# A change to a kernel

A Trainium2 kernel in Tile for eight cores. Each change is traced through the code before it is run; then its result is given, and at the end why.

## The inputs

From the reference program:

~~~python
kernel_name = 'mk_seq_preln_d1_jaxref_r4_e393f2'
~~~

The reference program's inputs, by name, type and shape, before any split over the cores:

~~~text
L0_attn_x: bfloat16 [32, 512, 256]
L0_attn_W_dq: bfloat16 [64, 256]
L0_attn_W_uq: bfloat16 [256, 64]
L0_attn_W_dkv: bfloat16 [64, 256]
L0_attn_W_uk: bfloat16 [256, 64]
L0_attn_W_uv: bfloat16 [256, 64]
L0_attn_W_o: bfloat16 [256, 256]
L0_ffn_weight: bfloat16 [256, 256]
L0_ffn_aux_weight1: bfloat16 [256, 256]
L0_ffn_aux_weight2: bfloat16 [256, 256]
L0_ffn_bias: bfloat16 [256]
~~~

## The kernel

This version passes the check below.

~~~python
from collections import defaultdict
from contextlib import ExitStack
from concourse import mybir
from concourse.kernels.custom_comms.operand import get_peer_info
from concourse.libnrt import PhysicalAddress, logical_to_physical_core_id
dt = mybir.dt
ALU = mybir.AluOpType
AF = mybir.ActivationFunctionType
AX = mybir.AxisListType
F16, F32, BF16 = dt.float16, dt.float32, dt.bfloat16
NB, T, C, NH, HD, KVL = 4, 512, 256, 16, 16, 64
NEG = -60000.0
EPS = 1e-5
def input_shard_spec():
    return {"L0_attn_x": (("core_a", "core_b", "hbm"), None, None)}
LAG = 10
NG = 6
NQ = 4 * NB
def kernel(tc, ins, outs):
    with ExitStack() as es:
        body(tc, ins, outs, es)
def to_rank0(arm):
    base = arm.logical - arm.logical % 8
    return get_peer_info(arm.pa, PhysicalAddress.from_phys(logical_to_physical_core_id(base, arm.node_id_4),
                                                           node_id=arm.node_id_4))
def body(tc, ins, outs, es):
    nc = tc.nc
    out = outs[0]
    x = ins["L0_attn_x"]
    ET = mybir.EngineType
    cst = es.enter_context(tc.sbuf_pool(name="cst", bufs=1))
    per = es.enter_context(tc.sbuf_pool(name="per", bufs=1))
    wk = es.enter_context(tc.sbuf_pool(name="wk", bufs=2))
    ptp = es.enter_context(tc.sbuf_pool(name="pt", bufs=5))
    psc = es.enter_context(tc.psum_pool(name="psc", bufs=2))
    pst = es.enter_context(tc.psum_pool(name="pst", bufs=4))
    es.enter_context(tc.manual_schedule(engines={ET.PE, ET.Activation, ET.DVE, ET.Pool, ET.SP}))
    def pm(shape, dtype, name):
        return pst.tile(shape, dtype, name=name, tag="b")
    xs = per.tile([128, NB, 4, C], BF16, name="xs")
    def load_x(b, js=range(4), eng=nc.sync):
        eng.dma_start(out=xs[:, b, js[0]:js[-1] + 1],
                      in_=x[b].rearrange("(j p) c -> p j c", p=128)[:, js[0]:js[-1] + 1])
    def load2(name, key, eng=nc.sync, copies=1):
        ap = ins[key].rearrange("(k p) m -> p k m", p=128)
        m = ap.shape[2]
        t = cst.tile([128, 2, copies * m], BF16, name=name)
        for i in range(copies):
            eng.dma_start(out=t[:, :, i * m:(i + 1) * m], in_=ap)
        return t
    load_x(0, range(0, 2))
    wuq = load2("wuq", "L0_attn_W_uq", nc.scalar)
    load_x(0, range(2, 4))
    wc = cst.tile([128, C], BF16, name="wc")
    nc.scalar.dma_start(out=wc[0:64], in_=ins["L0_attn_W_dq"][:, :])
    wuk = load2("wuk", "L0_attn_W_uk", nc.sync, 2)
    nc.scalar.dma_start(out=wc[64:128], in_=ins["L0_attn_W_dkv"][:, :])
    warm = cst.tile([128, 1], F32, name="warm")
    nc.vector.memset(warm[:], 0.0)
    nc.scalar.activation(out=warm[:], in_=warm[:], func=AF.Exp)
    onesb = cst.tile([128, 128], BF16, name="onesb")
    nc.vector.memset(onesb[:], 1.0)
    onesf = cst.tile([128, 512], F16, name="onesf")
    nc.vector.memset(onesf[:, 0:128], 1.0)
    nc.vector.memset(onesf[0:32, 128:512], 1.0)
    zer = cst.tile([32, 32], F16, name="zer")
    nc.vector.memset(zer[:], 0.0)
    mhalf = cst.tile([128, 4], F32, name="mhalf")
    nc.vector.memset(mhalf[:], -0.5)
    bsel = cst.tile([128, 128], BF16, name="bsel")
    nc.vector.memset(bsel[:], 0.0)
    nc.vector.memset(bsel[0:1, :], 1.0)
    biast = cst.tile([128, C], BF16, name="biast")
    nc.vector.memset(biast[:], 0.0)
    biasb = cst.tile([128, C], BF16, name="biasb")
    cmean = cst.tile([128, 128], F16, name="cmean")
    nc.vector.memset(cmean[:], 1.0 / C)
    def select(out, in_, pattern, base, cm, op, fill):
        nc.gpsimd.affine_select(out=out, in_=in_, pattern=pattern, base=base, channel_multiplier=cm,
                                compare_op=op, fill=fill)
    identb = cst.tile([128, 128], BF16, name="identb")
    select(identb[:], onesb[:], [[1, 128]], 0, -1, ALU.is_equal, 0.0)
    ident = cst.tile([128, 128], F16, name="ident")
    select(ident[:], onesf[:, 0:128], [[1, 128]], 0, -1, ALU.is_equal, 0.0)
    codes = cst.tile([128, 2, 544], F16, name="codes")
    sel = codes[:, 0, 0:512].rearrange("p (i t) -> p i t", i=4)
    tri = codes[:, 0, 512:544]
    selT = codes[:, 1, 0:512].rearrange("p (i t) -> p i t", i=4)
    triT = codes[:, 1, 512:544]
    BIG = 1024
    def fine_codes():
        one = onesf[0:32].rearrange("p (i t) -> p i t", i=4)
        select(sel[0:32], one, [[-32, 4], [1, 128]], 1, -1, ALU.is_equal, 0.0)
        select(sel[0:32], sel[0:32], [[-32, 4], [1, 128]], 1, BIG, ALU.is_ge, 1.0)
        select(tri[0:32], zer[:], [[-1, 32]], -1, 1, ALU.is_ge, NEG)
    def fine_codes_t():
        one = onesf[0:32].rearrange("p (i t) -> p i t", i=4)
        select(selT[0:32], one, [[-32, 4], [1, 128]], -1, -1, ALU.is_equal, 0.0)
        select(selT[0:32], selT[0:32], [[32, 4], [-1, 128]], 32 + 31 * BIG, -BIG, ALU.is_ge, 1.0)
        select(triT[0:32], zer[:], [[1, 32]], -1, -1, ALU.is_ge, NEG)
    def spread_codes(h):
        for r in range(1, 4):
            nc.sync.dma_start(out=codes[32 * r:32 * r + 32, h], in_=codes[0:32, h])
    fine_codes()
    spread_codes(0)
    onesk = cst.tile([128, 1], F32, name="onesk")
    nc.vector.tensor_reduce(out=onesk[:], in_=ident[:, 16:128:32], axis=AX.X, op=ALU.add)
    qPs = [per.tile([128, 4, T], F16, name=f"qP{u}") for u in range(2)]
    kPs = [per.tile([128, 4, T], F16, name=f"kP{u}") for u in range(2)]
    wcT = cst.tile([128, 2, 128], F16, name="wcT")
    WU = cst.tile([128, C], F16, name="WU")
    WP = cst.tile([128, 128], F16, name="WP")
    nc.vector.memset(WP[:].bitcast(F32), 0.0)
    G = cst.tile([64, 128], F16, name="G")
    veff = cst.tile([128, C], F16, name="veff")
    WF = cst.tile([128, 2, C], F16, name="WF")
    def pad_heads(ps):
        nc.vector.tensor_copy(out=WP[ps].rearrange("p (r d) -> p r d", d=32)[:, :, 0:16],
                              in_=WU[ps, 0:64].rearrange("p (r d) -> p r d", d=16))
    def transp2(src, dst):
        p = pm([128, 2, 2, 128], BF16, "tp")
        for a in range(2):
            for k in range(2):
                nc.tensor.transpose(p[:, a, k], src[:, k, a * 128:(a + 1) * 128], identb[:])
        nc.scalar.copy(out=dst[:], in_=p[:].rearrange("p a k m -> p a (k m)"))
    def contract(lhs, rhs, n=C):
        p = pm([lhs.shape[2], n], F32, "wp")
        for k in range(2):
            nc.tensor.matmul(p[:], lhsT=lhs[:, k], rhs=rhs[:, k], start=(k == 0), stop=(k == 1))
        return p
    def full(lhs, rhs):
        p = pm([128, 2, C], F32, "wp")
        for m in range(2):
            for k in range(2):
                nc.tensor.matmul(p[:, m], lhsT=lhs[:, k, m * 128:(m + 1) * 128], rhs=rhs[:, k],
                                 start=(k == 0), stop=(k == 1))
        return p
    def ln_stats(src, j, mv, nm):
        st = wk.tile([128, 6], F32, name="st" + nm)
        nc.vector.bn_stats(out=st[:], in_=src[:, j])
        nc.vector.bn_aggr(out=mv[:, j], in_=st[:])
    def ln_rstd(mv, nm, js=slice(0, 4), rs=None):
        if rs is None:
            rs = wk.tile([128, 4], F32, name="rs" + nm)
        nc.vector.tensor_scalar(out=rs[:, js], in0=mv[:, js, 1], scalar1=EPS, scalar2=None, op0=ALU.add)
        nc.gpsimd.tensor_tensor(out=rs[:, js], in0=rs[:, js], in1=mhalf[:, js], op=ALU.pow)
        return rs
    def ln_apply(eng, xn, src, j, mv, rs):
        eng.tensor_scalar(out=xn[:, j], in0=src[:, j], scalar1=mv[:, j, 0:1],
                          scalar2=rs[:, j:j + 1], op0=ALU.subtract, op1=ALU.mult)
    def ln_transpose(xn, xnT, copy, js=range(4)):
        n = len(js) * 128
        pT = pm([128, 2, n], F16, "xT")
        for i, j in enumerate(js):
            for k in range(2):
                nc.tensor.transpose(pT[:, k, i * 128:(i + 1) * 128], xn[:, j, k * 128:(k + 1) * 128], ident[:])
        copy(out=xnT[:, :, js[0] * 128:js[0] * 128 + n], in_=pT[:])
    state = {}
    def a_alloc(b):
        state[b] = dict(
            qP=qPs[b % 2], kP=kPs[b % 2],
            mv=wk.tile([128, 4, 2], F32, name="mv1"),
            xn=wk.tile([128, 4, C], F16, name="xn1"),
            xnT=wk.tile([128, 2, T], F16, name="xnT1"),
            u=wk.tile([128, 2, 2, T], F16, name="u"),
            cT=wk.tile([128, T], F16, name="cT"),
            V=wk.tile([128, 4, NH, 17], F16, name="V", bufs=3),
            x2=wk.tile([128, 4, C], F16, name="x2", bufs=3),
        )
        nc.gpsimd.memset(state[b]["V"][:, :, :, 16:17], 1.0)
        return state[b]
    def a_latent(b, copy, ts=slice(0, T)):
        s = state[b]
        n = ts.stop - ts.start
        p = pm([128, n], F32, "pj")
        for k in range(2):
            nc.tensor.matmul(p[:], lhsT=wcT[:, k], rhs=s["xnT"][:, k, ts], start=(k == 0), stop=(k == 1))
        copy(out=s["cT"][:, ts], in_=p[:])
    def a_first(b):
        s = state[b]
        ps = [pm([128, T], F32, "pj") for _ in range(2)]
        for i, p in enumerate(ps):
            rows = slice(64 * i, 64 * i + 64)
            nc.tensor.matmul(p[:], lhsT=WP[rows], rhs=s["cT"][rows], start=True, stop=True,
                             tile_position=(64 * i, 0))
        nc.vector.tensor_copy(out=s["qP"][:, 0], in_=ps[0][:])
        nc.scalar.activation(out=s["kP"][:, 0], in_=ps[1][:], func=AF.Identity, bias=onesk[:])
    def a_heads(b, a):
        s = state[b]
        ps = [pm([128, T], F32, "pj") for _ in range(2)]
        for i, p in enumerate(ps):
            rows = slice(64 * i, 64 * i + 64)
            nc.tensor.matmul(p[:], lhsT=WU[rows, a * 128:(a + 1) * 128], rhs=s["cT"][rows], start=True, stop=True,
                             tile_position=(64 * i, 0))
        for i, p in enumerate(ps):
            nc.scalar.copy(out=s["u"][:, i, a], in_=p[:])
    def a_place(b, i, q, slots=slice(0, 2), eng=nc.sync):
        s = state[b]
        dst = s["kP"] if i else s["qP"]
        for r in (2, 3, 0, 1):
            eng.dma_start(out=dst[32 * r:32 * r + 16, q:4:2][:, slots],
                          in_=s["u"][64 * q + 16 * r:64 * q + 16 * r + 16, i, slots])
    def a_v(b, s2):
        s = state[b]
        p = pm([128, 2, C], F32, "pj")
        for i in range(2):
            st = 2 * s2 + i
            nc.tensor.matmul(p[:, i], lhsT=s["cT"][64:128, st * 128:(st + 1) * 128], rhs=veff[64:128],
                             start=True, stop=True, tile_position=(64, 0))
        nc.scalar.copy(out=s["V"][:, 2 * s2:2 * s2 + 2, :, 0:16], in_=p[:].rearrange("p s (h d) -> p s h d", h=NH))
    def score(p, b, r, g, j):
        qP, kP = state[b]["qP"], state[b]["kP"]
        rs = slice(32 * r, 32 * r + 32)
        kr = slice(32 * r, 32 * r + 16)
        yield lambda: nc.tensor.matmul(p[:], lhsT=qP[kr, g, j * 128:(j + 1) * 128], rhs=kP[kr, g, 0:(j + 1) * 128],
                                       start=True, stop=False, tile_position=(32 * r, 0))
        for i in range(4):
            c0 = j * 128 + 32 * i
            yield lambda i=i, c0=c0: nc.tensor.matmul(p[:, c0:c0 + 32], lhsT=sel[rs, i], rhs=tri[rs],
                                                      start=False, stop=(i == 3), tile_position=(32 * r, 0))
    def reduce_max(out, in_):
        nc.vector.tensor_reduce(out=out, in_=in_, axis=AX.X, op=ALU.max, negate=True)
    def b_unit(n, k, nM):
        b, g = divmod(n, 4)
        p = psc.tile([128, 2, T], F32, name="sc")
        if k < 4:
            j, r0 = 3 - k // 2, 2 * (k % 2)
            w = 128 * (j + 1)
            ls = [list(score(p[:, h, 0:w], b, r0 + h, g, j)) for h in range(2)]
            return ls, lambda: reduce_max(nM[:, r0:r0 + 2, j], p[:, :, 0:w])
        r0 = 2 * (k % 2)
        ls = [list(score(p[:, h, 0:256], b, r0 + h, g, 1)) + list(score(p[:, h, 256:384], b, r0 + h, g, 0))
              for h in range(2)]
        def fin():
            reduce_max(nM[:, r0:r0 + 2, 1], p[:, :, 0:256])
            reduce_max(nM[:, r0:r0 + 2, 0], p[:, :, 256:384])
        return ls, fin
    def b_finish(n, nM):
        b, g = divmod(n, 4)
        pT = pm([16, 128], F16, "mT")
        nc.tensor.transpose(pT[:], nM[:].rearrange("p r j -> p (r j)"), ident[:])
        mT = wk.tile([16, 128], F16, name="mTs")
        nc.scalar.copy(out=mT[:], in_=pT[:])
        for r in (2, 3, 0, 1):
            nc.sync.dma_start(out=state[b]["qP"][32 * r + 16:32 * r + 17, g, :].rearrange("p (j t) -> p j t", j=4),
                              in_=mT[4 * r:4 * r + 4, :])
    UNITS = (((0, 0, 512),), ((1, 128, 512), (3, 384, 512)), ((2, 256, 512),))
    HALVES = (((0, 0, 256), (1, 128, 256)), ((0, 256, 512), (1, 256, 512)), ((2, 256, 512), (3, 384, 512)))
    def units_of(n):
        return HALVES if n == NQ - 1 else UNITS
    def score_t(p, b, unit, r, g):
        qP, kP = state[b]["qP"], state[b]["kP"]
        rs = slice(32 * r, 32 * r + 32)
        kr = slice(32 * r, 32 * r + 17)
        off = 0
        for i, t0, t1 in unit:
            diag = t0 == 128 * i
            yield lambda i=i, off=off, t0=t0, t1=t1, diag=diag: nc.tensor.matmul(
                p[:, off:off + t1 - t0], lhsT=kP[kr, g, i * 128:(i + 1) * 128], rhs=qP[kr, g, t0:t1],
                start=True, stop=not diag, tile_position=(32 * r, 0))
            for c in range(4) if diag else ():
                c0 = off + 32 * c
                yield lambda c=c, c0=c0: nc.tensor.matmul(
                    p[:, c0:c0 + 32], lhsT=selT[rs, c], rhs=triT[rs],
                    start=False, stop=(c == 3), tile_position=(32 * r, 0))
            off += t1 - t0
    def c_pair(n, ui, rr, heads, wide):
        b, g = divmod(n, 4)
        unit = units_of(n)[ui]
        tot = sum(t1 - t0 for _, t0, t1 in unit)
        e = ptp.tile([128, 2, 512], F16, name=f"e{ui}")
        if wide:
            pp = psc.tile([128, 2, T], F32, name="sc")
            ps = [pp[:, 0], pp[:, 1]]
        else:
            ps = [pm([128, T], F32, "st")[:] for _ in range(2)]
        for h, r in enumerate(rr):
            off = 0
            for i, t0, t1 in unit:
                for t in range(t0, t1, 128):
                    heads[r][i, t // 128] = e[:, h, off:off + 128]
                    off += 128
        def fin():
            if wide:
                nc.scalar.activation(out=e[:, :, 0:tot], in_=pp[:, :, 0:tot], func=AF.Exp)
            else:
                for h in range(2):
                    nc.scalar.activation(out=e[:, h, 0:tot], in_=ps[h][:, 0:tot], func=AF.Exp)
        return [list(score_t(ps[h], b, unit, r, g)) for h, r in enumerate(rr)], fin
    def pv(n, heads, po, rr, js=range(4)):
        b, g = divmod(n, 4)
        V = state[b]["V"]
        for j in js:
            for r in rr:
                for i in range(j + 1):
                    nc.tensor.matmul(po[:, j - js[0], r, :], lhsT=heads[r][i, j], rhs=V[:, i, 4 * g + r, :],
                                     start=(i == 0), stop=(i == j))
    def pv_out(n, po, eng, js=range(4)):
        b, g = divmod(n, 4)
        gs = slice(64 * g, 64 * g + 64)
        jj = slice(js[0], js[-1] + 1)
        m = len(js)
        rec = wk.tile([128, m, 4, 1], F32, name=f"rec{m}")
        nc.vector.reciprocal(out=rec[:], in_=po[:, :, :, 16:17])
        y = wk.tile([128, m, 64], F32, name=f"y{m}")
        nc.vector.tensor_tensor(out=y[:].rearrange("p j (h d) -> p j h d", h=4),
                                in0=po[:, :, :, 0:16], in1=rec[:].broadcast_to([128, m, 4, 16]), op=ALU.mult)
        eng.tensor_tensor(out=state[b]["x2"][:, jj, gs], in0=y[:], in1=xs[:, b, jj, gs], op=ALU.add)
    def d_alloc(b):
        state[b].update(
            mv2=wk.tile([128, 4, 2], F32, name="mv2"),
            xn2=wk.tile([128, 4, C], F16, name="xn2"),
            xnT2=wk.tile([128, 2, T], F16, name="xnT2"),
            th=wk.tile([128, 4, C], F16, name="th"),
            ob=per.tile([128, 4, C], BF16, name=f"ob{b}"),
        )
    def d_ffn(b, s2, eng):
        s = state[b]
        p = pm([128, 2, C], F32, "pj")
        for i in range(2):
            j = 2 * s2 + i
            for k in range(2):
                nc.tensor.matmul(p[:, i], lhsT=s["xnT2"][:, k, j * 128:(j + 1) * 128], rhs=WF[:, k],
                                 start=(k == 0), stop=False)
            nc.tensor.matmul(p[:, i], lhsT=bsel[:], rhs=biast[:], start=False, stop=True)
        sl = slice(2 * s2, 2 * s2 + 2)
        nc.scalar.activation(out=s["th"][:, sl], in_=p[:], func=AF.Tanh)
        eng.tensor_tensor(out=s["ob"][:, sl], in0=s["th"][:, sl], in1=s["x2"][:, sl], op=ALU.add)
    PIECES = [(b, (0, 1, 2, 3)) for b in range(NB - 1)] + [(NB - 1, (0, 1)), (NB - 1, (2, 3))]
    land = [per.tile([128, 7, len(js) * C], BF16, name=f"land{i}") for i, (b, js) in enumerate(PIECES)]
    cc = es.enter_context(tc.collective(replica_groups=[list(range(8))], shared_outs=[t[:] for t in land],
                                        sems=len(PIECES)))
    def mine(i):
        b, js = PIECES[i]
        return state[b]["ob"][:, js[0]:js[-1] + 1]
    def send(i):
        for arm in tc.SwitchCoreId([ET.Pool], n=128):
            rank = arm.logical % 8
            if rank:
                to = to_rank0(arm)
                cc.remote_dma(land[i][:, rank - 1], mine(i).rearrange("p j c -> p (j c)"), remote_sem=cc.sems[i],
                              pid=to.peer_pid, routing_id=to.peer_routing_id, dma_engine_mask=to.peer_dma_mask)
            else:
                cc.wait_entry_barrier(synchronizes=[land[i][:]])
                total = 0
                for r in range(1, 8):
                    peer = PhysicalAddress.from_phys(logical_to_physical_core_id(arm.logical + r, arm.node_id_4),
                                                     node_id=arm.node_id_4)
                    total += bin(get_peer_info(peer, arm.pa).peer_dma_mask).count("1")
                cc.wait_inc(cc.sems[i], total, acquire=[land[i][:]])
    def store(i):
        b, js = PIECES[i]
        for arm in tc.SwitchCoreId([ET.SP], n=128):
            if arm.logical % 8 == 0:
                for r in range(8):
                    nc.sync.dma_start(
                        out=out[NB * r + b].rearrange("(j p) c -> p j c", p=128)[:, js[0]:js[-1] + 1],
                        in_=land[i][:, r - 1].rearrange("p (j c) -> p j c", j=len(js)) if r else mine(i))
    s0 = a_alloc(0)
    p = pm([128, 2, 128], BF16, "tp")
    for k in range(2):
        nc.tensor.transpose(p[:, k], wc[:, k * 128:(k + 1) * 128], identb[:])
    nc.scalar.copy(out=wcT[:], in_=p[:])
    p = pm([64, 2, 128], BF16, "tp")
    for k in range(2):
        nc.tensor.transpose(p[:, k], wuq[:, k], identb[:])
    nc.scalar.mul(out=WU[0:64], in_=p[:].rearrange("p k m -> p (k m)"), mul=0.25)
    p = contract(wuq, wuk, 128)
    nc.scalar.copy(out=G[:], in_=p[:])
    rs = None
    for js in (range(0, 2), range(2, 4)):
        for j in js:
            ln_stats(xs[:, 0], j, s0["mv"], "1")
        rs = ln_rstd(s0["mv"], "1", slice(js[0], js[-1] + 1), rs)
    for j in range(4):
        ln_apply(nc.vector, s0["xn"], xs[:, 0], j, s0["mv"], rs)
    nc.gpsimd.memset(kPs[1][:], 1.0)
    fine_codes_t()
    spread_codes(1)
    ln_transpose(s0["xn"], s0["xnT"], nc.scalar.copy, range(0, 2))
    p = pm([128, C], F32, "wp")
    nc.tensor.matmul(p[:], lhsT=G[:], rhs=wc[0:64], start=True, stop=True)
    nc.scalar.copy(out=WU[64:128], in_=p[64:128])
    ln_transpose(s0["xn"], s0["xnT"], nc.vector.tensor_copy, range(2, 4))
    for h in range(2):
        a_latent(0, nc.scalar.copy, slice(256 * h, 256 * h + 256))
    pad_heads(slice(0, 64))
    pad_heads(slice(64, 128))
    a_first(0)
    wuv = load2("wuv", "L0_attn_W_uv", nc.sync, 2)
    wo = load2("wo", "L0_attn_W_o")
    load_x(1)
    w1 = load2("w1", "L0_ffn_weight")
    w2 = load2("w2", "L0_ffn_aux_weight1")
    w3 = load2("w3", "L0_ffn_aux_weight2")
    bias = ins["L0_ffn_bias"].rearrange("(o c) -> o c", o=1)
    nc.sync.dma_start(out=biast[0:1, :], in_=bias)
    nc.sync.dma_start(out=biasb[:], in_=bias.broadcast_to([128, C]))
    load_x(2)
    load_x(3)
    fill = defaultdict(list)
    pe_fill = set()
    def at(g, fn, pe=False):
        fill[g].append(fn)
        if pe:
            pe_fill.add(fn)
    woT = cst.tile([128, 2, C], BF16, name="woT")
    w1T = cst.tile([128, 2, C], BF16, name="w1T")
    W12T = cst.tile([128, 2, C], F16, name="W12T")
    def fold(dst, mk, rows=slice(0, 128)):
        p = mk()
        nc.scalar.copy(out=dst[rows], in_=p[rows])
    def center_wf():
        p = pm([128, C], F32, "wp")
        for k in range(2):
            nc.tensor.matmul(p[:], lhsT=cmean[:], rhs=WF0[:, k], start=(k == 0), stop=(k == 1))
        for k in range(2):
            nc.vector.tensor_tensor(out=WF[:, k], in0=WF0[:, k], in1=p[:], op=ALU.subtract)
    WF0 = cst.tile([128, 2, C], F16, name="WF0")
    at(0, lambda: nc.gpsimd.memset(kPs[0][:, 1:4], 1.0))
    at(0, lambda: a_heads(0, 0))
    at(0, lambda: a_heads(0, 1))
    at(0, lambda: a_place(0, 0, 1))
    at(0, lambda: a_place(0, 1, 1, eng=nc.scalar))
    at(1, lambda: a_place(0, 0, 0, slice(1, 2)))
    at(1, lambda: a_place(0, 1, 0, slice(1, 2)))
    at(3, lambda: transp2(wo, woT))
    at(5, lambda: fold(veff, lambda: contract(wuv, woT), slice(64, 128)))
    at(8, lambda: a_v(0, 0))
    at(9, lambda: a_v(0, 1))
    at(18, lambda: transp2(w1, w1T))
    at(20, lambda: fold(W12T, lambda: full(w2, w1T)))
    at(21, lambda: fold(WF0, lambda: full(W12T, w3)))
    at(27, center_wf)
    for b in range(1, NB):
        g0 = 24 * (b - 1)
        at(g0 + 2, lambda b=b: a_alloc(b))
        for j in range(4):
            at(g0 + 2 + j, lambda b=b, j=j: ln_stats(xs[:, b], j, state[b]["mv"], "1"))
        at(g0 + 5, lambda b=b: state[b].update(rs=ln_rstd(state[b]["mv"], "1")))
        for j in range(4):
            at(g0 + 5, lambda b=b, j=j: ln_apply(nc.gpsimd, state[b]["xn"], xs[:, b], j, state[b]["mv"],
                                                 state[b]["rs"]))
        at(g0 + 9, lambda b=b: ln_transpose(state[b]["xn"], state[b]["xnT"], nc.scalar.copy), True)
        at(g0 + 10, lambda b=b: a_latent(b, nc.scalar.copy), True)
        for a in range(2):
            at(g0 + 12 + a, lambda b=b, a=a: a_heads(b, a), True)
        for k, (q, i) in enumerate(((0, 0), (0, 1), (1, 0), (1, 1))):
            at(g0 + (13, 15, 19, 21)[k], lambda b=b, q=q, i=i: a_place(b, i, q))
        for s2 in range(2):
            at(g0 + 33 + s2, lambda b=b, s2=s2: a_v(b, s2), True)
    for b in range(NB - 1):
        g0 = 24 * (b + 1) + LAG + 2
        at(g0, lambda b=b: d_alloc(b))
        for j in range(4):
            at(g0 + 1 + j, lambda b=b, j=j: ln_stats(state[b]["x2"], j, state[b]["mv2"], "2"))
        at(g0 + 4, lambda b=b: state[b].update(rs2=ln_rstd(state[b]["mv2"], "2")))
        for j in range(4):
            at(g0 + 4, lambda b=b, j=j: ln_apply(nc.gpsimd, state[b]["xn2"], state[b]["x2"], j, state[b]["mv2"],
                                                 state[b]["rs2"]))
        at(g0 + 9, lambda b=b: ln_transpose(state[b]["xn2"], state[b]["xnT2"], nc.scalar.copy), True)
        for s2 in range(2):
            at(g0 + 11 + s2, lambda b=b, s2=s2: d_ffn(b, s2, nc.gpsimd), True)
        at(g0 + 12, lambda b=b: send(b))
        at(min(g0 + 20, NG * NQ + LAG - 2), lambda b=b: store(b))
    nMs, heads = {}, {}
    pos = {}
    def pv_piece(n, half):
        if half == 0:
            pos[n] = pm([128, 4, 4, 17], F32, "po")
        pv(n, heads[n], pos[n], (2 * half, 2 * half + 1))
        if half == 1:
            pv_out(n, pos[n], nc.gpsimd if n < NQ - 2 else nc.vector)
    for n in range(NQ):
        at(NG * n + NG, lambda n=n: b_finish(n, nMs[n]))
        for half in range(2) if n < NQ - 1 else ():
            at(NG * n + LAG + NG + half, lambda n=n, half=half: pv_piece(n, half), True)
    bl = NB - 1
    last = {}
    def l_attend(h):
        js = range(2 * h, 2 * h + 2)
        po = pm([128, 2, 4, 17], F32, "po")
        pv(NQ - 1, heads[NQ - 1], po, (2, 3, 0, 1), js)
        pv_out(NQ - 1, po, nc.vector, js)
        s = state[bl]
        ln_transpose(s["x2"], s["xnT2"], nc.scalar.copy if h else nc.vector.tensor_copy, js)
        quad_stats(3, js)
        for j in js:
            nc.vector.bn_aggr(out=s["mv2"][:, j], in_=last["st"][:, j].rearrange("p q s -> p (q s)"))
        last["rs"] = ln_rstd(s["mv2"], "2", slice(2 * h, 2 * h + 2), last.get("rs"))
    def l_ffn(h):
        s = state[bl]
        js = range(2 * h, 2 * h + 2)
        p = pm([128, 2, C], F32, "pj")
        for i, j in enumerate(js):
            for k in range(2):
                nc.tensor.matmul(p[:, i], lhsT=s["xnT2"][:, k, j * 128:(j + 1) * 128], rhs=WF[:, k],
                                 start=(k == 0), stop=(k == 1))
        for i, j in enumerate(js):
            nc.vector.scalar_tensor_tensor(out=last["hs"][:, j], in0=p[:, i], scalar=last["rs"][:, j:j + 1],
                                           in1=biasb[:], op0=ALU.mult, op1=ALU.add)
        sl = slice(2 * h, 2 * h + 2)
        nc.scalar.activation(out=s["th"][:, sl], in_=last["hs"][:, sl], func=AF.Tanh)
        nc.vector.tensor_tensor(out=s["ob"][:, sl], in0=s["th"][:, sl], in1=s["x2"][:, sl], op=ALU.add)
        send(NB - 1 + h)
    def quad_stats(g, js):
        for j in js:
            nc.vector.bn_stats(out=last["st"][:, j, g], in_=state[bl]["x2"][:, j, 64 * g:64 * g + 64])
    def l_alloc():
        d_alloc(bl)
        last["hs"] = wk.tile([128, 4, C], F16, name="hs")
        last["st"] = wk.tile([128, 4, 4, 6], F32, name="st3")
    end = NG * NQ + LAG
    at(end - 16, l_alloc)
    for g in range(3):
        at(NG * (4 * bl + g) + LAG + NG + 2, lambda g=g: quad_stats(g, range(4)))
    at(end - 4, lambda: l_attend(0))
    at(end - 2, lambda: l_ffn(0))
    for gi in range(NG * NQ + LAG):
        lists, fins = [], []
        if gi < NG * NQ:
            n, k = divmod(gi, NG)
            if k == 0:
                nMs[n] = wk.tile([128, 4, 4], F16, name="nM")
            ls, fin = b_unit(n, k, nMs[n])
            lists += ls
            fins.append(fin)
        ci = gi - LAG
        if 0 <= ci < NG * NQ:
            n, k = divmod(ci, NG)
            if k == 0:
                heads[n] = [{} for _ in range(4)]
            ls, fin = c_pair(n, k // 2, (2, 3) if k % 2 == 0 else (0, 1), heads[n], gi >= NG * NQ)
            lists += ls
            fins.append(fin)
        split = len(lists) == 4 and any(fn in pe_fill for fn in fill[gi - 1])
        for part in ((lists[:2], lists[2:]) if split else (lists,)):
            while any(part):
                for l in part:
                    if l:
                        l.pop(0)()
        for fin in fins:
            fin()
        for fn in fill[gi]:
            fn()
    l_attend(1)
    l_ffn(1)
    for h in range(2):
        store(NB - 1 + h)
~~~

## The check

Each version is built for the chip and then run in the instruction-level simulator with its race detector on. The run must end, and the outputs must be finite and agree with the reference within bounds. A version can fail by a data race, a semaphore race, a deadlock, NaN or inf, wrong values, a read of memory that it has not written, or a refusal by the build. The simulator fills memory that was never written with NaN and refuses most reads of bytes that still belong to an earlier tile. Tile gives a tile its slot at its first write; tiles of one tag take their slots in the order in which the code first writes them, while other ready work may be reordered; a deadlock over slots is found when the kernel is built. The race detector takes semaphore waits and drains, with what follows from them, as order. Queue order serves between TensorE's matmuls and transposes, except in the row-tile case below; on another engine it does not order a compute instruction's write after an earlier compute instruction's read, whatever the distance. It also counts as data races, when nothing orders them, two engines on one PSUM bank and 32-partition quadrant, reads included; two matmuls from different row tiles of one tiling mode into one bank and quadrant; and two Pool instructions in which different Q7 cores both read or both write the same 16 partitions, the cores being counted from each operand's start partition. A wait on an engine's compute instruction covers its earlier compute instructions. Most reads of SBUF or PSUM bytes last written under another tensor's name are refused, padding included.

## Change 1, to the kernel above

~~~diff
--- before.py
+++ after.py
@@ -387,17 +387,6 @@
     pad_heads(slice(0, 64))
     pad_heads(slice(64, 128))
     a_first(0)
-    wuv = load2("wuv", "L0_attn_W_uv", nc.sync, 2)
-    wo = load2("wo", "L0_attn_W_o")
-    load_x(1)
-    w1 = load2("w1", "L0_ffn_weight")
-    w2 = load2("w2", "L0_ffn_aux_weight1")
-    w3 = load2("w3", "L0_ffn_aux_weight2")
-    bias = ins["L0_ffn_bias"].rearrange("(o c) -> o c", o=1)
-    nc.sync.dma_start(out=biast[0:1, :], in_=bias)
-    nc.sync.dma_start(out=biasb[:], in_=bias.broadcast_to([128, C]))
-    load_x(2)
-    load_x(3)
     fill = defaultdict(list)
     pe_fill = set()
     def at(g, fn, pe=False):
@@ -417,6 +406,19 @@
         for k in range(2):
             nc.vector.tensor_tensor(out=WF[:, k], in0=WF0[:, k], in1=p[:], op=ALU.subtract)
     WF0 = cst.tile([128, 2, C], F16, name="WF0")
+    late = {}
+    def late_loads():
+        late["wuv"] = load2("wuv", "L0_attn_W_uv", nc.sync, 2)
+        late["wo"] = load2("wo", "L0_attn_W_o")
+        load_x(1)
+        late["w1"] = load2("w1", "L0_ffn_weight")
+        late["w2"] = load2("w2", "L0_ffn_aux_weight1")
+        late["w3"] = load2("w3", "L0_ffn_aux_weight2")
+        bias = ins["L0_ffn_bias"].rearrange("(o c) -> o c", o=1)
+        nc.sync.dma_start(out=biast[0:1, :], in_=bias)
+        nc.sync.dma_start(out=biasb[:], in_=bias.broadcast_to([128, C]))
+        load_x(2)
+        load_x(3)
     at(0, lambda: nc.gpsimd.memset(kPs[0][:, 1:4], 1.0))
     at(0, lambda: a_heads(0, 0))
     at(0, lambda: a_heads(0, 1))
@@ -424,29 +426,31 @@
     at(0, lambda: a_place(0, 1, 1, eng=nc.scalar))
     at(1, lambda: a_place(0, 0, 0, slice(1, 2)))
     at(1, lambda: a_place(0, 1, 0, slice(1, 2)))
-    at(3, lambda: transp2(wo, woT))
-    at(5, lambda: fold(veff, lambda: contract(wuv, woT), slice(64, 128)))
-    at(8, lambda: a_v(0, 0))
-    at(9, lambda: a_v(0, 1))
-    at(18, lambda: transp2(w1, w1T))
-    at(20, lambda: fold(W12T, lambda: full(w2, w1T)))
-    at(21, lambda: fold(WF0, lambda: full(W12T, w3)))
+    at(1, late_loads)
+    at(9, lambda: transp2(late["wo"], woT))
+    at(10, lambda: fold(veff, lambda: contract(late["wuv"], woT), slice(64, 128)))
+    at(11, lambda: a_v(0, 0))
+    at(13, lambda: a_v(0, 1))
+    at(18, lambda: transp2(late["w1"], w1T))
+    at(20, lambda: fold(W12T, lambda: full(late["w2"], w1T)))
+    at(21, lambda: fold(WF0, lambda: full(W12T, late["w3"])))
     at(27, center_wf)
     for b in range(1, NB):
         g0 = 24 * (b - 1)
-        at(g0 + 2, lambda b=b: a_alloc(b))
+        g1 = g0 + (2 if b == 1 else 0)
+        at(g1, lambda b=b: a_alloc(b))
         for j in range(4):
-            at(g0 + 2 + j, lambda b=b, j=j: ln_stats(xs[:, b], j, state[b]["mv"], "1"))
-        at(g0 + 5, lambda b=b: state[b].update(rs=ln_rstd(state[b]["mv"], "1")))
+            at(g1 + j, lambda b=b, j=j: ln_stats(xs[:, b], j, state[b]["mv"], "1"))
+        at(g1 + 3, lambda b=b: state[b].update(rs=ln_rstd(state[b]["mv"], "1")))
         for j in range(4):
-            at(g0 + 5, lambda b=b, j=j: ln_apply(nc.gpsimd, state[b]["xn"], xs[:, b], j, state[b]["mv"],
+            at(g1 + 3, lambda b=b, j=j: ln_apply(nc.gpsimd, state[b]["xn"], xs[:, b], j, state[b]["mv"],
                                                  state[b]["rs"]))
-        at(g0 + 9, lambda b=b: ln_transpose(state[b]["xn"], state[b]["xnT"], nc.scalar.copy), True)
-        at(g0 + 10, lambda b=b: a_latent(b, nc.scalar.copy), True)
+        at(g1 + 10, lambda b=b: ln_transpose(state[b]["xn"], state[b]["xnT"], nc.scalar.copy), True)
+        at(g1 + 11, lambda b=b: a_latent(b, nc.scalar.copy), True)
         for a in range(2):
-            at(g0 + 12 + a, lambda b=b, a=a: a_heads(b, a), True)
+            at(g1 + 13 + a, lambda b=b, a=a: a_heads(b, a), True)
         for k, (q, i) in enumerate(((0, 0), (0, 1), (1, 0), (1, 1))):
-            at(g0 + (13, 15, 19, 21)[k], lambda b=b, q=q, i=i: a_place(b, i, q))
+            at(g1 + (14, 15, 18, 20)[k], lambda b=b, q=q, i=i: a_place(b, i, q))
         for s2 in range(2):
             at(g0 + 33 + s2, lambda b=b, s2=s2: a_v(b, s2), True)
     for b in range(NB - 1):
@@ -458,10 +462,10 @@
         for j in range(4):
             at(g0 + 4, lambda b=b, j=j: ln_apply(nc.gpsimd, state[b]["xn2"], state[b]["x2"], j, state[b]["mv2"],
                                                  state[b]["rs2"]))
-        at(g0 + 9, lambda b=b: ln_transpose(state[b]["xn2"], state[b]["xnT2"], nc.scalar.copy), True)
+        at(g0 + 10, lambda b=b: ln_transpose(state[b]["xn2"], state[b]["xnT2"], nc.scalar.copy), True)
         for s2 in range(2):
-            at(g0 + 11 + s2, lambda b=b, s2=s2: d_ffn(b, s2, nc.gpsimd), True)
-        at(g0 + 12, lambda b=b: send(b))
+            at(g0 + 12 + s2, lambda b=b, s2=s2: d_ffn(b, s2, nc.gpsimd), True)
+        at(g0 + 13, lambda b=b: send(b))
         at(min(g0 + 20, NG * NQ + LAG - 2), lambda b=b: store(b))
     nMs, heads = {}, {}
     pos = {}
@@ -513,7 +517,7 @@
     end = NG * NQ + LAG
     at(end - 16, l_alloc)
     for g in range(3):
-        at(NG * (4 * bl + g) + LAG + NG + 2, lambda g=g: quad_stats(g, range(4)))
+        at(max(NG * (4 * bl + g) + LAG + NG + 2, 99), lambda g=g: quad_stats(g, range(4)))
     at(end - 4, lambda: l_attend(0))
     at(end - 2, lambda: l_ffn(0))
     for gi in range(NG * NQ + LAG):
~~~

### Trace

1. Hunks in order.
 (a) The loads of `wuv`, `wo`, `w1`, `w2`, `w3`, the two bias DMAs and `load_x(1..3)` leave the code after `a_first(0)`.
 (b) They return as `late_loads()`, with the tiles kept in the dict `late`; the `cst` tiles, `xs`, `biast` and `biasb` are written there.
 (c) `late_loads` runs at group 1. `transp2(wo)` moves 3→9, the `veff` fold 5→10, `a_v(0,·)` 8,9→11,13.
 (d) For b≥1, `g1` is `g0+2` (b=1) or `g0`. Allocation, statistics, normalisation, transposes, latent, heads and placements shift; `a_v(b)` stays at `g0+33`.
 (e) The second `ln_transpose`, `d_ffn` and `send` each move one group later.
 (f) `quad_stats` is held to group 99 or later.

2. Names. Does any use of `late[...]` run before it is filled? `at(1, late_loads)` fills it at group 1; the uses are lambdas evaluated at 9, 10, 18, 20 and 21. No other code uses the local `bias` or the removed names. Closed.

3. First reads of late-loaded bytes. `load_x(1)` is written at group 1, and the first read, `ln_stats(xs[:, 1], 0, ...)`, is at g1=2. `xs` 2 and 3 are first read at 24 and 48. `biast[0:1]` is overwritten after its memset and read in `d_ffn(0)` at group 48; `biasb` is read only in `l_ffn`. All writes precede their reads in code order, so Tile has dependencies on which to wait. `xs[:, 0]` is a different region of the tile and was loaded before. Closed.

4. SP queue. Within fill[1] the two `a_place(0, ·, 0, slice(1, 2))` calls were registered first, so SP issues them and then the loads. They need `a_heads(0, ·)`, issued at group 0, which needs only `cT(0)` and `WU`. No late load feeds those, so there is no cycle. The next `b_finish` DMA at group 6 follows the loads in issue order.

5. Is V(0) complete before its reader? `transp2(late["wo"], woT)` is at 9, `fold(veff, ...)` at 10, `a_v(0, 0)` at 11, `a_v(0, 1)` at 13. The first reader is `pv_piece(0, 0)` at NG·0+LAG+NG = 16. The fold writes veff rows 64:128, exactly what `a_v` reads, and the ones column comes from `a_alloc`. Closed with three groups to spare.

6. Are qP/kP ready and free? b=1: g1=2, placements at 16, 17, 20, 22, with scores starting at 24. b=2: g1=24, placements at 38, 39, 42, 44, with scores at 48. b=3: 62, 63, 66, 68, with scores at 72. Their u source: `a_heads` at 15,16 / 37,38 / 61,62. `a_place(q=0)` takes u rows 0:64 of both a's, so both heads calls must precede it. At b=1 group 16 holds `a_heads(1,1)` and `a_place(1,0,0)`; the heads lambda is registered earlier in the same loop body, so it runs first. For b=2 the same holds at 38. Reuse of qPs[0] by b=2: the last reader for b=0 is `c_pair` with ci=23, gi=33, before 38. For b=3 over b=1: ci=47, gi=57, before 62. Row 16 of kP keeps its ones because placements write only 16 rows of each 32. Closed.

7. `wk` slots with the earlier `a_alloc`. Allocation alone takes no slot; first writes matter. V has bufs=3: the V(3) memset at 48 needs V(0), last read by `pv_piece(3, 1)` at 16+18+1=35. V(2) at 24 takes the third slot. cT(2) is written at 35 over cT(0), last read at 13; cT(3) is written at 59 over cT(1), last read by `a_v(1, 1)` at 34. mv1(2) at 24, xn1(2) at 27, xnT1(2) at 34 and u(2) at 37 all take slots whose b=0 readers ran by group 1. Each release precedes its need in code order.

8. PSUM tag `"b"`, 4 slots: could the shifted work lock out a slot while `po` is held? `po` lives from a group ≡4 (mod 6) to the next, ≡5. In the ≡5 group the order is two `st` tiles, read by `fin`, then other fills, then half 1. Even if slots rotate strictly, po+st+st leaves one more. Work moved to ≡5: `a_latent(2)` at 35 and `a_latent(3)` at 59, one tile each, so four in total. `a_v(0, 0)` at 11 precedes any `po`. `a_heads`, which takes two tiles, falls at 15, 16, 37, 38, 61, 62, residues 3, 4, 1, 2, 1, 2; at 16 it runs before `pv_piece(0, 0)`, registered later. The second `ln_transpose` at 46, 70, 94 is ≡4, also before half 0. `d_ffn` at 48,49, 72,73 and 96,97 is at ≡0,1. No group exceeds four, so no slot cycle appears.

9. Splitting. `split` reads fill[gi-1] against `pe_fill`, so moved entries split other groups. A split only reorders the `sc` list ahead of the `st` list on TensorE. The two write different tiles, and each head has its own bank: `p[:, h]` is 512 fp32 = 2 KiB, one bank as the Trainium skill's PSUM page gives it. Row tiles therefore never meet in one bank at once, and a reused slot waits for its reader. Closed.

10. Send and store. For b=2, g0=84: `d_ffn` at 96 and 97, `send(2)` at 97. In the body of the loop over b, `d_ffn(b, 1)` is registered before `send`, so `ob` is complete in code order. `store(2)` is at min(104, 104)=104, after the send. For b=0: 49 then 56; b=1: 73 then 80. On rank 0, Pool stays in `wait_inc` until the peers have sent; the peers' sends follow from their own data and the entry barrier, not from rank 0's later Pool work. No new cycle.

11. `quad_stats`: g=0 at max(90, 99)=99, g=1 at max(96, 99)=99, g=2 at max(102, 99)=102. x2 group 0 is finished by `pv_piece(12, 1)` at 89, group 1 at 95, group 2 at 101. `l_alloc` at 90 made `last["st"]`. At 102 the `quad_stats` entry was registered before `l_attend(0)`, whose `bn_aggr` reads quads 0 to 2 and adds 3 itself. Every byte is written first.

12. Space and operands. The tiles are the same in shape and number, so growth is nil. No new operand form or engine appears; ln work stays on Vector and Pool with partition-0 starts, so Pool cores keep the same partitions.

13. Weighing. No suspicion survived. The riskiest new access is `pv_piece(0, 0)` reading V(0), now filled as late as group 13, and it is closed by its registration at group 16. Second is `a_latent` at 35 beside a held `po`, closed by the count of four. The forecast is that the version passes.

Verdict before the run: it passes the check (chance of passing: 92 in 100).

### Result

The version passed the check.

## Why change 1 passed

A near version read memory that it had not written, or went out of bounds:

~~~text
concourse.bass_interp.WorkerFailure: Worker process crashed during simulation: 1 (exit code 1), 2 (exit code 1), 3 (exit code 1), 4 (exit code 1), 5 (exit code 1), 6 (exit code 1), 7 (exit code 1), 8 (exit code 1)
Worker 1 raised RuntimeError: Attempt to read data for sbuf tensor u_353 (id: 63) accessed memory that's partially uninitialized
(The other workers' errors are in this exception's `raised`, and on stderr.)
~~~

From that version to this one:

~~~diff
--- before.py
+++ after.py
@@ -451,5 +451,5 @@
             at(g1 + 13 + a, lambda b=b, a=a: a_heads(b, a), True)
         for k, (q, i) in enumerate(((0, 0), (0, 1), (1, 0), (1, 1))):
-            at(g0 + (15, 16, 19, 21)[k], lambda b=b, q=q, i=i: a_place(b, i, q))
+            at(g1 + (14, 15, 18, 20)[k], lambda b=b, q=q, i=i: a_place(b, i, q))
         for s2 in range(2):
             at(g0 + 33 + s2, lambda b=b, s2=s2: a_v(b, s2), True)
~~~

The likeliest break was `a_place(1, 0, 0)`. It reads `s["u"][64 * q + 16 * r:..., i, slots]` with `slots` 0:2, so it needs both `a_heads(1, 0)` and `a_heads(1, 1)`. The heads are keyed to `g1 + 13 + a`, and for b=1 `g1` is 2, so they run at groups 15 and 16.

The line `at(g1 + (14, 15, 18, 20)[k], ...)` puts the first placement at 16. The heads loop is registered above it, so `a_heads(1, 1)` is written first. For b=2 the heads are at 37 and 38 and the first placement at 38; for b=3, 61, 62 and 62.

The near version differs only in that line, `g0 + (15, 16, 19, 21)[k]`. With g0=0 it placed at 15, one group before `a_heads(1, 1)`. The second half of `u` was then unwritten, which is the message's `u_353` "partially uninitialized" memory; by the group numbers b=1 is the only instance. At b=2 and 3, `g0` equals `g1` and the first placement comes at 39 and 63, after the heads.

The rule comes from the message and the code: a reader traced before its writer has no write to wait for. Keying both to `g1` keeps them together.

The trace in hindsight. The forecast was right. Step 6 decided it: it put `a_heads(1,1)` and `a_place(1,0,0)` in group 16 and found the heads registered first.

Two steps are false. Step 8, "No group exceeds four": groups 16, 34 and 58 each first write five tag-`"b"` tiles (16: two `st`, two from `a_heads`, one `po`). `po` is written last there, and the pass shows that Tile found no slot cycle. Step 10, "Pool stays in `wait_inc` until the peers have sent": `cc.wait_inc` here only declares the count and holds no engine; rank 0's later accesses to `land[i]`, in `store`, wait for it.

The pass settles the slot doubts of steps 7 and 8; chip behaviour was not run.

To carry over. When a change moves a group of scheduled steps by a per-iteration base such as `g1`, recompute the group of every producer and consumer for each b, including registration order within one group; a consumer left on `g0`, if its offset is right where the two bases agree, fails only where they differ.
